# A change to a kernel

A Trainium2 kernel in raw Bass. Each change is traced through the code before it is run; then its result is given, and at the end why.

## The inputs

From the reference program:

~~~python
kernel_name = 'mk_adj_preln_d4_adj_r2_37c2c0'
~~~

The reference program's inputs, by name, type and shape:

~~~text
x: float32 [4096, 128]
adj: float32 [4096, 4096]
L0_gnn_W: float32 [128, 128]
L0_gnn_b: float32 [128]
L1_gnn_inlayer2: float32 [4096, 256]
L1_gnn_W1: float32 [128, 256]
L1_gnn_w2: float32 [128]
L1_gnn_b2: float32 []
L1_gnn_w3: float32 [128]
L1_gnn_b3: float32 []
L2_gnn_weight: float32 [128, 128]
L3_gnn_embed: float32 [128, 128]
L3_gnn_layer: float32 [256, 128]
L3_gnn_embed_bias: float32 [128]
L3_gnn_layer_bias: float32 [128]
~~~

## The kernel

This version passes the check below. Parts that the changes do not touch are left out, as marked.

~~~python
import itertools
from contextlib import ExitStack
import concourse.bass as bass
from concourse import mybir
F32 = mybir.dt.float32
F32R = mybir.dt.float32r
BF16 = mybir.dt.bfloat16
ALU = mybir.AluOpType
ACT = mybir.ActivationFunctionType
AX = mybir.AxisListType
P = 128
N = 4096
F = 128
TILES = N // P
R4 = 4
ROWS = R4 * P
BLOCKS = N // ROWS
QUARTERS = 4
QCOLS = N // QUARTERS
QT = QCOLS // P
HALF = N // 2
LAG = 3
BUFS = 4
STEPS = BLOCKS * TILES
TAKE_SUMS, STAGE, WEIGH = 3, 4, 5
TURN_H, EMBED_H, TAKE_PQ2, LOGS2, DOT2, TANH2, MOBIUS2, LOGS2B, LATE2 = 18, 20, 22, 21, 24, 28, 33, 39, 44
TAKE_PQ3, TANH3, W3, LOGS3, TANH3B, MOBIUS3 = 6, 11, 22, 15, 33, 39
LN_EPS = 1e-5
DEG_EPS = 1e-8
H_EPS = 1e-7
MAX_TANH = 1.0 - 1e-6
MASKED = -1e9
SLOPE = 0.01
SPARES = 12
ORDER0 = [0] + list(range(BLOCKS - 1, 0, -1))
RUNS = [(b, 0, R4 * b) for b in range(1, BLOCKS)] + [(b, R4 * b, TILES) for b in ORDER0]
BELOW = BLOCKS - 1
RUN_START = [sum(j2 - j1 for _, j1, j2 in RUNS[:r]) for r in range(len(RUNS) + 1)]
UNITS0 = [(b, c) for b in ORDER0 for c in range(R4 * b // QT, QUARTERS)]
L0_USES = len(UNITS0) // QUARTERS
POST0_STEPS = 11
POST0 = []
for _o in range(BLOCKS):
    POST0.append(max(RUN_START[BELOW + _o + 1] - RUN_START[BELOW] + LAG + 4, POST0[-1] + POST0_STEPS if POST0 else 0))
GROUPS = TILES // R4
ESTEPS = TILES * GROUPS
def build(nc, x_d, adj_d, w0_d, b0_d, in2_d, w1_d, w2_d, b2_d, w3_d, b3_d, wg2_d, emb_d, lay_d, eb_d, lb_d, out_d):
    ctx = ExitStack()
    with ctx:
        def sb(name, shape, dt=F32):
            return ctx.enter_context(nc.sbuf_tensor(name, shape, dt))
        def sem(name):
            return ctx.enter_context(nc.semaphore(name))
        X = sb("X", [P, TILES, F])
        H = sb("H", [P, TILES, F])
        YA = [sb("YA_hi", [P, TILES, F], F32R), sb("YA_lo", [P, TILES, F], F32R)]
        ring = sb("ring", [P, 4, N])
        quarter = [ring[:, c, :].rearrange("p (r m) -> p r m", r=R4) for c in range(QUARTERS)]
        xw = sb("xw", [P, R4, F])
        yw = sb("yw", [P, R4, F])
        hw = sb("hw", [P, R4, F])
        early = ExitStack()
        e_over = early.enter_context(nc.sbuf_tensor("e_over", [P, N], F32))
        early.close()
        early = ExitStack()
        ones = early.enter_context(nc.sbuf_tensor("ones", [P, P], F32))
        w2B = early.enter_context(nc.sbuf_tensor("w2B", [P, P], F32))
        u2B = early.enter_context(nc.sbuf_tensor("u2B", [P, 2 * F], F32))
        W1 = early.enter_context(nc.sbuf_tensor("W1", [P, 2 * F], F32))
        u3B = early.enter_context(nc.sbuf_tensor("u3B", [P, 2, P], F32))
        early.close()
        hv = sb("hv", [P, R4, F])
        tw = sb("tw", [P, R4, F])
        hT = tw[:, :, :].rearrange("p r n -> p (r n)")
        stage_hi = sb("stage_hi", [P, R4, F], F32R)
        stage_lo = sb("stage_lo", [P, R4, F], F32R)
        oT = [sb(f"oT{e}", [P, ROWS]) for e in range(2)]
        pq = sb("pq", [P, R4, 2 * F])
        sink = sb("sink", [P, R4, F], BF16)
        sink2 = sb("sink2", [P, R4, F], BF16)
        idf = sb("idf", [P, P])
        idr = sb("idr", [P, P], F32R)
        W0 = sb("W0", [P, F])
        W2 = sb("W2", [P, F])
        EL = sb("EL", [P, 2 * F])
        IL = sb("IL", [P, 2 * F])
        w23 = sb("w23", [P, 2])
        u23 = sb("u23", [P, 2, 2])
        b0B = sb("b0B", [P, F])
        eB = sb("eB", [P, F])
        lB = sb("lB", [P, F])
        b23 = sb("b23", [P, 2])
        y2 = sb("y2", [P, 2])
        nhalf = sb("nhalf", [P, TILES])
        half = sb("half", [P, R4])
# ... lines 96 to 102 left out
        nh2 = sb("nh2", [P, TILES])
        dpart = sb("dpart", [P, QUARTERS, R4])
        st = sb("st", [P, R4, 6])
        mv = sb("mv", [P, R4, 2])
# ... lines 107 to 130 left out
        in2T = early.enter_context(nc.sbuf_tensor("in2T", [P, 2, 2, ROWS], F32))
        products1 = early.enter_context(nc.sbuf_tensor("products1", [P, TILES // 2, 2 * F], BF16))
        early.close()
        early = ExitStack()
        ET = early.enter_context(nc.sbuf_tensor("ET", [P, BUFS, R4, P], F32))
        R = early.enter_context(nc.sbuf_tensor("R", [P, HALF], F32))
# ... lines 137 to 140 left out
        f2B = early.enter_context(nc.sbuf_tensor("f2B", [P, N], F32))
        e_beside = early.enter_context(nc.sbuf_tensor("e_beside", [P, N], F32))
        early.close()
        unwanted = e_beside[:, :].bitcast(BF16)
        LG = [e_beside[:, :], ring[:, 2, :], ring[:, 3, :], e_over[:, :]]
        YB = [sb("YB_hi", [P, TILES, F], F32R), sb("YB_lo", [P, TILES, F], F32R)]
        FEATURES = [YA, YA, YB]
        in2 = [H[:, :, :].rearrange("p (t k) f -> p t (k f)", k=2),
               e_beside[:, :].rearrange("p (t m) -> p t m", m=2 * F)]
        TP = [ctx.enter_context(nc.psum_tensor(f"TP{i}", [P, ROWS], F32)) for i in range(BUFS)]
        OT = [ctx.enter_context(nc.psum_tensor(f"OT{i}", [P, ROWS], F32)) for i in range(2)]
        PP = ctx.enter_context(nc.psum_tensor("PP", [P, 2, ROWS], F32))
        PQ = PP[:, :, :].rearrange("p a (r n) -> p (a r) n", n=2 * F)
        sums_in = sem("sums_in")
        consts_in = sem("consts_in")
        x_in = sem("x_in")
        in2_in = [sem(f"in2_in{i}") for i in range(4)]
# ... lines 158 to 172 left out
        f_copied = sem("f_copied")
        summed = sem("summed")
        summed_act = sem("summed_act")
        part_kept = sem("part_kept")
        deg_ready = sem("deg_ready")
# ... lines 178 to 189 left out
        yhi_ready = sem("yhi_ready")
# ... lines 191 to 215 left out
        hT_turned = sem("hT_turned")
        hT_ready = sem("hT_ready")
# ... lines 218 to 239 left out
        il_ready = sem("il_ready")
        x_final = sem("x_final")
        stored = sem("stored")
        block = ctx.enter_context(nc.Block())
        ROWTILE_USES = BLOCKS + L0_USES
        QUARTER_USES = [None,
                        [ROWTILE_USES + TILES // 2] * 2 + [ROWTILE_USES] * 2,
                        [ROWTILE_USES + BLOCKS + TILES // 2] * 2 + [ROWTILE_USES + BLOCKS] * 2]
        SUMS_DMAS, CONST_DMAS = 5, 8
        PER2 = 63
        PER3 = 47
        def tiles_of(t, s):
            return t[:, bass.ds(s * R4, R4), :]
        def cols_of(t, s):
            return t[:, bass.ds(s * R4, R4)]
        def per_row(t):
            return t.rearrange("p (r o) -> p r o", o=1).to_broadcast([P, R4, F])
        def per_col(t):
            return t.rearrange("p (o n) -> p o n", o=1).to_broadcast([P, R4, F])
        def spare_column(e):
            return (spare[:, e, i:i + 1] for i in itertools.cycle(range(SPARES)))
        def part_of(b):
            return H[:, b * R4:(b + 1) * R4, :].rearrange("p r n -> p (r n)")
        def run_of_block(s):
            return s - 1
        def column_blocks_below(s, c):
            return min(max(R4 * s - QT * c, 0), QT)
        def settle(carrier, s, value):
            eng, carry = carrier
            eng.wait_ge(s, value)
            if not isinstance(value, int):
                carry()
        def blocks_loop(eng, body):
            body(0, True)
            with eng.Fori(1, BLOCKS // 2) as q:
                body(q, False)
        @block.sync
        def _(sp):
            def load(s, c):
                sp.dma_start(quarter[c], adj_d[bass.ds(s * ROWS, ROWS), c * QCOLS:(c + 1) * QCOLS]
                             .rearrange("(r p) m -> p r m", p=P)).then_inc(adj_in[c], 16)
            def load_pass(base, after):
                for c in range(QUARTERS):
                    after(c)
                    load(0, c)
                with sp.Fori(1, BLOCKS) as s:
                    for c in range(QUARTERS):
                        sp.wait_ge(turned, s * TILES + (base - TILES + QT * (c + 1)))
                        load(s, c)
            def quarter_used(s, c):
                if s == 0:
                    sp.wait_ge(summed, c + 1)
                elif c % 2 == 0:
                    sp.wait_ge(summed, QUARTERS + (s - 1) * 2 + c // 2 + 1)
                else:
                    sp.wait_ge(summed_act, (s - 1) * 2 + c // 2 + 1)
                if column_blocks_below(s, c):
                    sp.wait_ge(turned, RUN_START[run_of_block(s)] + QT * c + column_blocks_below(s, c))
            for i in range(4):
                sp.dma_start(in2[i // 2][:, (i % 2) * 2 * R4:(i % 2 + 1) * 2 * R4, :],
                             in2_d[i * 2 * ROWS:(i + 1) * 2 * ROWS, :].rearrange("(t p) m -> p t m", p=P))\
                    .then_inc(in2_in[i], 16)
            for c in range(QUARTERS):
                load(0, c)
                if c == 1:
                    sp.dma_start(X[:, :, :], x_d.rearrange("(t p) f -> p t f", p=P)).then_inc(x_in, 16)
            for s in range(1, BLOCKS):
                for c in range(QUARTERS):
                    quarter_used(s - 1, c)
                    load(s, c)
            unit_end = [RUN_START[BELOW + ORDER0.index(b)] + QT * (c + 1) - R4 * b for b, c in UNITS0]
            for n, (b, c) in enumerate(UNITS0):
                slot = n % QUARTERS
                if n < QUARTERS:
                    quarter_used(BLOCKS - 1, slot)
                else:
                    sp.wait_ge(turned, unit_end[n - QUARTERS])
                first = max(b * ROWS - c * QCOLS, 0)
                sp.dma_start(quarter[slot][:, :, first:QCOLS],
                             adj_d[b * ROWS:(b + 1) * ROWS, c * QCOLS + first:(c + 1) * QCOLS]
                             .rearrange("(r p) m -> p r m", p=P)).then_inc(adj_in[slot], 16)
            for e in range(2):
                sp.wait_ge(turned, unit_end[len(UNITS0) - QUARTERS + e])
                sp.dma_start(ring[:, e, :], adj_d[e * P:(e + 1) * P, :]).then_inc(adj_in[e], 16)
            with sp.Fori(1, TILES // 2) as u:
                for e in range(2):
                    sp.wait_ge(multiplied, u * 4 + (2 * e - 2))
                    sp.dma_start(ring[:, e, :], adj_d[bass.ds(u * (2 * P) + e * P, P), :]).then_inc(adj_in[e], 16)
            def after_layer1(c):
                if c < 2:
                    sp.wait_ge(multiplied, 2 * (TILES - 2 + c + 1))
                else:
                    sp.wait_ge(et_turned, ESTEPS - GROUPS * (4 - c))
            load_pass(STEPS, after_layer1)
            load_pass(2 * STEPS, lambda c: sp.wait_ge(turned, 2 * STEPS - TILES + QT * (c + 1)))
            out_v = out_d.rearrange("(t p) f -> p t f", p=P)
            for s in range(BLOCKS):
                sp.wait_ge(x_final, s + 1)
                sp.dma_start(out_v[:, s * R4:(s + 1) * R4, :], X[:, s * R4:(s + 1) * R4, :]).then_inc(stored, 16)
            sp.wait_ge(stored, 16 * BLOCKS)
        @block.tensor
        def _(pe):
# ... lines 342 to 366 left out
            def turn(p, s, j):
                c = j // QT
                if j % QT == 0:
                    pe.wait_ge(adj_in[c], s * 16 + 16 * (QUARTER_USES[p][c] + 1))
                for r in range(R4):
                    mm = pe.transpose(TP[j % BUFS][:, r * P:(r + 1) * P],
                                      quarter[c][:, r, (j % QT) * P:(j % QT + 1) * P], idf[:, :])
                mm.then_inc(turned, 1)
            def product(p, s, e, j, first_block):
# ... lines 376 to 394 left out
            def weigh(p, s, e):
# ... lines 396 to 401 left out
                else:
                    if not (p == 1 and isinstance(s, int) and s == 0):
                        pe.wait_ge(pq_ready, s + (p - 1) * BLOCKS)
                for r in range(R4):
# ... lines 406 to 411 left out
            def turn_h(s):
                pe.wait_ge(hw_ready, s + 1)
                for r in range(R4):
                    mm = pe.transpose(PP[:, 1, r * P:(r + 1) * P], hw[:, r, :], idf[:, :])
                mm.then_inc(hT_turned, 1)
            def embed_h(s):
                pe.wait_ge(hT_ready, s + 1)
                for r in range(R4):
                    mm = pe.matmul(PQ[:, r, :], hT[:, r * P:(r + 1) * P], EL[:, :], start=True, stop=True)
                mm.then_inc(pq_done, 1)
            def stages(p, block_of, j):
                s, e = block_of
                if j == WEIGH:
                    weigh(p, s, e)
                if p == 1 and j == TURN_H:
                    turn_h(s)
                if p == 1 and j == EMBED_H:
                    embed_h(s)
            def gcn_pass(p):
                def body(q, first):
                    for k in range(2 * TILES):
                        e, j = divmod(k, TILES)
                        turn(p, q * 2 + e, j)
                        if k >= LAG:
                            e2, j2 = divmod(k - LAG, TILES)
                            product(p, q * 2 + e2, e2, j2, first and e2 == 0)
                        elif not first:
                            product(p, q * 2 - 1, 1, TILES + k - LAG, False)
                        elif p == 2:
                            product(1, BLOCKS - 1, 1, TILES + k - LAG, False)
                        if first and e == 0:
# ... lines 443 to 451 left out
            def turn0(k, r, j):
# ... lines 453 to 456 left out
                else:
                    slot, uses = UNITS0.index((b, c)) % QUARTERS, BLOCKS + UNITS0.index((b, c)) // QUARTERS
                if j % QT == 0 or j == j1:
                    pe.wait_ge(adj_in[slot], 16 * (uses + 1))
                for i in range(R4):
                    mm = pe.transpose(TP[k % BUFS][:, i * P:(i + 1) * P],
                                      quarter[slot][:, i, (j % QT) * P:(j % QT + 1) * P], idf[:, :])
                mm.then_inc(turned, 1)
            def product0(k, r, j):
                b, j1, j2 = RUNS[r]
                if j == j1:
                    if r < 2:
                        pe.wait_ge(f_copied, BLOCKS)
                    elif r < BELOW + 2:
                        pe.wait_ge(part_kept, r - 1)
                    else:
# ... lines 473 to 486 left out
            pe.wait_ge(ident_r, 1)
            pe.wait_ge(consts_in, 16 * CONST_DMAS)
            steps = [(r, j) for r, (_, j1, j2) in enumerate(RUNS) for j in range(j1, j2)]
            for k, (r, j) in enumerate(steps):
# ... lines 491 to 493 left out
                if k - RUN_START[BELOW] + 2 in POST0:
                    o = POST0.index(k - RUN_START[BELOW] + 2)
                    weigh(0, o, o % 2)
            for k in range(STEPS - LAG, STEPS):
                product0(k, *steps[k])
            weigh(0, BLOCKS - 1, (BLOCKS - 1) % 2)
            def turn_e(t, i, g):
                if g % (GROUPS // 2) == 0:
                    pe.wait_ge(exp_done, t * 2 + (g // (GROUPS // 2) + 1))
                for k in range(R4):
                    mm = pe.transpose(TP[g % BUFS][:, k * P:(k + 1) * P],
                                      LG[i % 4][:, (g * R4 + k) * P:(g * R4 + k + 1) * P], idf[:, :])
                mm.then_inc(et_turned, 1)
# ... lines 507 to 517 left out
                    mm = pe.matmul(OT[i // R4][:, r * P:(r + 1) * P], ET[:, g % BUFS, k, :], H[:, g * R4 + k, :],
                                   start=(g == 0 and k == 0), stop=(g == GROUPS - 1 and k == R4 - 1))
                mm.then_inc(et_used, 1)
            def attend(q, first):
                for i in range(2 * R4):
                    for g in range(GROUPS):
                        turn_e(q * 8 + i, i, g)
                        i2, g2 = (i, g - 2) if g >= 2 else (i - 1, g + GROUPS - 2)
                        if i2 >= 0:
                            product_e(q * 8 + i2, q * 2 + i2 // R4, i2, g2, first and i2 == 0, first)
                        elif not first:
                            product_e(q * 8 - 1, q * 2 - 1, 7, g2, False, False)
            blocks_loop(pe, attend)
            for g in range(GROUPS - 2, GROUPS):
                product_e(TILES - 1, BLOCKS - 1, 7, g, False, False)
            gcn_pass(1)
            gcn_pass(2)
        @block.scalar
        def _(act):
            act_spare = spare_column(0)
            act_carry = (act, lambda: act.activation(next(act_spare), nhalf[:, 0:1], ACT.Copy))
            column, row = (lambda d: d.rearrange("(n a) -> n a", a=1)), (lambda d: d.rearrange("(a n) -> a n", a=1))
            for dst, src in ((W1, w1_d), (w23[:, 0:1], column(w2_d)), (w23[:, 1:2], column(w3_d)),
                             (b23[:, 0:1], row(b2_d).to_broadcast([P, 1])),
                             (b23[:, 1:2], row(b3_d).to_broadcast([P, 1]))):
                act.dma_start(dst[:, :], src).then_inc(sums_in, 16)
            for dst, src in ((W0, w0_d), (W2, wg2_d), (EL[:, 0:F], emb_d), (EL[:, F:2 * F], lay_d[0:F, :]),
                             (IL[:, F:2 * F], lay_d[F:2 * F, :]), (b0B, row(b0_d).to_broadcast([P, F])),
                             (eB, row(eb_d).to_broadcast([P, F])), (lB, row(lb_d).to_broadcast([P, F]))):
                act.dma_start(dst[:, :], src).then_inc(consts_in, 16)
            act.wait_ge(ident, 2)
            act.activation(idr[:, :], idf[:, :], ACT.Copy).then_inc(ident_r, 1)
            act.wait_ge(consts, 5)
            act.wait_ge(sums_in, 16 * SUMS_DMAS)
            act.activation(w2B[:, :], ones[:, :], ACT.Copy, scale=w23[:, 0:1]).then_inc(w2_spread, 1)
            act.wait_ge(u_done, 1)
            act.activation(u2B[:, :], PP[:, 0, 0:2 * F], ACT.Copy).then_inc(u2_copied, 1)
            act.activation(u23[:, :, :].rearrange("p a b -> p (a b)"), PP[:, 1, 0:4], ACT.Copy).then_inc(u_copied, 1)
            act.wait_ge(u_copied, 1)
            act.wait_ge(consts, 5)
            act.activation(u3B[:, 0, :], ones[:, :], ACT.Copy, scale=u23[:, 0, 1:2])
            act.activation(u3B[:, 1, :], ones[:, :], ACT.Copy, scale=u23[:, 1, 1:2]).then_inc(u_spread, 1)
            for s in range(BLOCKS):
                e = s % 2
                for k in range(2):
                    act.wait_ge(in2_turned, s * 2 + (k + 1))
                    act.activation(in2T[:, e, k, :], TP[2 * e + k][:, :], ACT.Copy).then_inc(in2_copied, 1)
                act.wait_ge(f_done, s + 1)
                act.activation(f2B[:, s * ROWS:(s + 1) * ROWS], OT[e][:, :], ACT.Identity, bias=b23[:, 1:2])\
                   .then_inc(f_copied, 1)
            act.wait_ge(consts_in, 16 * CONST_DMAS)
            act.activation(sink[:, 0, :], eB[:, :], ACT.Square, accum_out=y2[:, 0:1]).then_inc(y2_done, 1)
            act.wait_ge(y2_done, 1)
            act.activation(sink[:, 1, :], lB[:, :], ACT.Square, accum_out=y2[:, 1:2]).then_inc(y2_done, 1)
            def row_sum(s, c, r):
                if c == 1 and r == 0:
                    act.wait_ge(deg_ready, s)
                if r == 0:
                    act.wait_ge(adj_in[c], 16 * (s + 1))
                n = (c // 2) * R4 + r
                ins = act.activation(unwanted[:, n * QCOLS:(n + 1) * QCOLS], quarter[c][:, r, :], ACT.Copy,
                                     accum_out=dpart[:, c, r:r + 1])
                if r == R4 - 1:
                    ins.then_inc(summed_act, 1)
            def split_hi0(k):
                act.wait_ge(turned, k + 1)
                if k < BUFS:
                    act.wait_ge(f_done, BLOCKS)
                else:
                    act.wait_ge(spent, k - BUFS + 1)
                act.activation(hi[:, k % BUFS, :], TP[k % BUFS][:, :], ACT.Copy).then_inc(hi_done, 1)
            def keep_part(r):
                act.wait_ge(spent, RUN_START[r + 1])
                act.activation(part_of(RUNS[r][0]), OT[r % 2][:, :], ACT.Copy).then_inc(part_kept, 1)
            def bend(t, i, c):
                half_of = slice(c * HALF, (c + 1) * HALF)
                act.activation(LG[i % 4][:, half_of], f2B[:, half_of], ACT.Relu, bias=mf1[:, bass.ds(t, 1)],
                               scale=SLOPE - 1.0).then_inc(bent, 1)
            act.wait_ge(mf1_ready, 1)
            for s in range(1, BLOCKS):
                r = run_of_block(s)
                for c in range(QUARTERS):
                    for i in range(QT):
                        if i < column_blocks_below(s, c):
                            split_hi0(RUN_START[r] + c * QT + i)
                        if r and c * QT + i == LAG:
                            keep_part(r - 1)
                        if c % 2 and i % 2:
                            row_sum(s, c, i // 2)
            act.wait_ge(summed_act, 2 * (BLOCKS - 1))
            for c in range(2):
                bend(0, 0, c)
            for k in range(RUN_START[BELOW], STEPS):
                split_hi0(k)
                if k == RUN_START[BELOW] + LAG:
                    keep_part(BELOW - 1)
            def split_hi(p, s, j, first):
                act.wait_ge(turned, s * TILES + (p * STEPS + j + 1))
                if first and j < BUFS and p == 1:
                    act.wait_ge(et_used, ESTEPS)
                else:
                    act.wait_ge(spent, s * TILES + (p * STEPS + j - BUFS + 1))
                act.activation(hi[:, j % BUFS, :], TP[j % BUFS][:, :], ACT.Copy).then_inc(hi_done, 1)
            def take_sums(p, s, e):
                act.wait_ge(spent, s * TILES + (p * STEPS + TILES))
                act.activation(oT[e][:, :], OT[e][:, :], ACT.Copy).then_inc(oT_ready, 1)
            def squares(src, dst, ready, part=None):
                for r in range(R4) if part is None else (2 * part, 2 * part + 1):
                    ins = act.activation(sink[:, r, :], src[:, r, 0:F], ACT.Square, accum_out=dst[:, r:r + 1])
                if part != 0:
                    ins.then_inc(ready, 1)
            def take_hT(s):
                act.wait_ge(hT_turned, s + 1)
                act.activation(hT, PP[:, 1, :], ACT.Copy).then_inc(hT_ready, 1)
            def take_pq(p, s):
                if p == 1:
                    act.wait_ge(pq_done, s + 1)
                else:
                    act.wait_ge(post_done, s + (2 * BLOCKS + 1))
                if not (p == 1 and isinstance(s, int) and s == 0):
                    act.wait_ge(pq_used, s + (p - 1) * BLOCKS)
                    if p == 1:
                        act.wait_ge(q_kept, s)
                    else:
                        act.wait_ge(q_kept, BLOCKS)
                act.activation(pq[:, :, :], PQ[:, :, :], ACT.Copy).then_inc(pq_ready, 1)
            def logs(n):
                act.wait_ge(nrm_ready, n)
                act.activation(ln1[:, :], nrc[:, :], ACT.Ln, bias=1.0)
                act.activation(ln2[:, :], nrc[:, :], ACT.Ln, bias=1.0, scale=-1.0).then_inc(ln_ready, 1)
            def tanh(n):
                act.wait_ge(nth_ready, n)
                act.activation(th[:, :], nth[:, :], ACT.Tanh).then_inc(th_ready, 1)
            L2_LOGS, L2_TANHS = 2 * BLOCKS, BLOCKS
            def post2(s, j):
                if j == TURN_H - 1:
                    act.wait_ge(hw_ready, s + 1)
                    squares(hw, sq1, sq1_ready, 0)
                if j == TURN_H:
                    squares(hw, sq1, sq1_ready, 1)
                if j == TURN_H + 1:
                    take_hT(s)
                if j == TAKE_PQ2:
                    take_pq(1, s)
                if j == TAKE_PQ2 + 1:
                    act.wait_ge(pq_ready, s + 1)
                    squares(pq, sq2, sq2_ready, 0)
                if j == TAKE_PQ2 + 2:
                    squares(pq, sq2, sq2_ready, 1)
                if j == LOGS2:
                    logs(s * 2 + 1)
                if j == TANH2:
                    tanh(s + 1)
                if j == MOBIUS2 + 3:
                    act.wait_ge(mixed, s + 1)
                    squares(hv, sq3, sq3_ready, 0)
                if j == MOBIUS2 + 4:
                    squares(hv, sq3, sq3_ready, 1)
                if j == LOGS2B:
                    logs(s * 2 + 2)
            def post3(s, j):
# ... lines 679 to 696 left out
            def gcn_pass(p):
                def stages(p, s, e, j):
                    if j == TAKE_SUMS:
                        take_sums(p, s, e)
                    (None, post2, post3)[p](s, j)
                def body(q, first):
                    for k in range(2 * TILES):
                        e, j = divmod(k, TILES)
                        split_hi(p, q * 2 + e, j, first and e == 0)
                        if not first:
                            stages(p, q * 2 + (e - 2), e, TILES + j)
                        if not (first and e == 0):
# ... lines 709 to 721 left out
            def exps(t, i, c):
                lg = LG[i % 4][:, c * HALF:(c + 1) * HALF]
                act.wait_ge(m_ready, t + 1)
                act.activation(lg, lg, ACT.Exp, bias=negm[:, i % 4:i % 4 + 1],
                               accum_out=rsum[:, i // R4, c, i % R4:i % R4 + 1]).then_inc(exp_done, 1)
            def take_e(t, g, first_tile):
                act.wait_ge(et_turned, t * GROUPS + (g + 1))
                if first_tile and g < BUFS:
                    act.wait_ge(spent, STEPS)
                else:
                    act.wait_ge(et_used, t * GROUPS + (g - BUFS + 1))
                act.activation(ET[:, g % BUFS, :, :].rearrange("p k m -> p (k m)"), TP[g % BUFS][:, :], ACT.Copy)\
                   .then_inc(et_copied, 1)
            def beside(t, i, first_tile, parts):
                for g in range(GROUPS):
                    if g % 2 == 0:
                        parts[g // 2]()
                    take_e(t, g, first_tile)
# ... lines 740 to 742 left out
                    def bend_part(c):
                        if not first:
                            settle(act_carry, et_turned, t * GROUPS + ((c + 1) * (GROUPS // 2) - 4 * GROUPS))
                        elif i == 3:
                            act.wait_ge(post_done, BLOCKS)
                        elif i > 3:
                            act.wait_ge(et_turned, (i - 4) * GROUPS + (c + 1) * (GROUPS // 2))
                        elif i:
                            act.wait_ge(turned, STEPS)
                        bend(t, i, c)
# ... lines 753 to 774 left out
        def _(dve):
            dve_spare = spare_column(1)
            dve_carry = (dve, lambda: dve.memset(next(dve_spare), 0.0))
            def ln_sums(prep, s, part):
                if part == 0:
                    dve.wait_ge(x_new, s + (prep * BLOCKS + 1))
                for r in (2 * part, 2 * part + 1):
                    ins = dve.bn_stats(st[:, r, :], xw[:, r, :])
                if part:
                    ins.then_inc(bn_stat, 1)
            def ln_variance(prep, s):
                n = s + (prep * BLOCKS + 1)
                settle(dve_carry, bn_stat, n)
                for r in range(R4):
                    ins = dve.bn_aggr(mv[:, r, :], st[:, r, :])
                ins.then_inc(bn_agg, 1)
                dve.wait_ge(bn_agg, n)
                dve.tensor_scalar(ve[:, :], mv[:, :, 1], LN_EPS, None, ALU.add).then_inc(var_ready, 1)
            def ln_scale(prep, s, part):
                if part == 0:
                    dve.wait_ge(rstd_ready, s + (prep * BLOCKS + 1))
                for r in (2 * part, 2 * part + 1):
                    ins = dve.tensor_scalar(yw[:, r, :], xw[:, r, :], mv[:, r, 0:1], rs[:, r:r + 1],
                                            ALU.subtract, ALU.mult)
                if part:
                    ins.then_inc(normed, 1)
            def ln_relu(prep, s, b):
                dve.wait_ge(normed, s + (prep * BLOCKS + 1))
                if prep == 1:
                    dve.tensor_scalar(tiles_of(H, b), yw[:, :, :], 0.0, None, ALU.max).then_inc(h_ready, 1)
                elif prep == 3:
                    dve.tensor_scalar(hw[:, :, :], yw[:, :, :], 0.0, None, ALU.max).then_inc(hw_ready, 1)
                else:
                    dve.tensor_scalar(tiles_of(YA[0], s), yw[:, :, :], 0.0, None, ALU.max).then_inc(yhi_ready, 1)
            def ln_lo(prep, s):
                dve.wait_ge(yhi_ready, s + (prep // 2 * BLOCKS + 1))
                dve.scalar_tensor_tensor(out=tiles_of(YA[1], s), in0=yw[:, :, :], scalar=0.0,
                                         in1=tiles_of(YA[0], s).bitcast(F32), op0=ALU.max, op1=ALU.subtract)\
                   .then_inc(y_ready, 1)
            def keep_x(prep, s):
                dve.tensor_scalar(tiles_of(X, s), xw[:, :, :], 1.0, None, ALU.mult).then_inc(x_kept, 1)
            def stage(p, s):
                dve.wait_ge(spent, s * TILES + p * STEPS)
                dve.tensor_scalar(stage_hi[:, :, :], tiles_of(YA[0], s).bitcast(F32), 1.0, None, ALU.mult)
                dve.tensor_scalar(stage_lo[:, :, :], tiles_of(YA[1], s).bitcast(F32), 1.0, None, ALU.mult)\
                   .then_inc(staged, 1)
            dve.wait_ge(u2_copied, 1)
            for t in range(TILES):
                if t % (2 * R4) == 0:
                    dve.wait_ge(in2_in[t // (2 * R4)], 16)
                if t == TILES // 2:
                    dve.wait_ge(f1_summed, 1)
                ins = dve.tensor_tensor_reduce(products1[:, t % (TILES // 2), :], in2[t // 16][:, t % 16, :], u2B[:, :], 1.0, 0.0,
                                               ALU.mult, ALU.add, f1[:, t:t + 1])
                if t % (TILES // 2) == TILES // 2 - 1:
                    ins.then_inc(f1_summed, 1)
            dve.wait_ge(f1_summed, 2)
            dve.wait_ge(sums_in, 16 * SUMS_DMAS)
# ... lines 833 to 836 left out
            def row_sum(s, c, r):
                if c == 0 and r == 0 and s:
                    dve.wait_ge(deg_ready, s)
                if r == 0:
                    dve.wait_ge(adj_in[c], 16 * (s + 1))
                ins = dve.tensor_reduce(dpart[:, c, r:r + 1], quarter[c][:, r, :], AX.X, ALU.add)
                if r == R4 - 1:
                    ins.then_inc(summed, 1)
            def split_lo0(k):
                dve.wait_ge(hi_done, k + 1)
                dve.tensor_tensor(lo[:, k % BUFS, :], TP[k % BUFS][:, :], hi[:, k % BUFS, :].bitcast(F32),
                                  ALU.subtract).then_inc(lo_done, 1)
            def features0(s, j):
                if j < 2:
                    ln_scale(0, s, j)
                if j == 2:
                    ln_relu(0, s, s)
                if j == 3:
                    ln_lo(0, s)
            def norm0(s, j):
                if j == 0:
                    if s:
                        dve.wait_ge(y_ready, s)
                    dve.tensor_copy(xw[:, :, :], tiles_of(X, s)).then_inc(x_new, 1)
                if j in (1, 2):
                    ln_sums(0, s, j - 1)
                if j == 3:
                    ln_variance(0, s)
            for s in range(BLOCKS):
                for c in range(QUARTERS):
                    for i in range(QT):
                        if i < column_blocks_below(s, c):
                            split_lo0(RUN_START[run_of_block(s)] + c * QT + i)
                        if i % 2 and (c % 2 == 0 or s == 0):
                            row_sum(s, c, i // 2)
                        if i % 2 and c == 1 and s:
                            features0(s - 1, i // 2)
                        if i % 2 and c == 3:
                            norm0(s, i // 2)
                if s:
                    dve.wait_ge(summed_act, 2 * s)
                dve.wait_ge(summed, QUARTERS + 2 * s)
                dve.tensor_reduce(deg[:, s * R4:(s + 1) * R4], dpart[:, :, :].rearrange("p c r -> p r c"), AX.X,
                                  ALU.add).then_inc(deg_ready, 1)
            dve.wait_ge(consts_in, 16 * CONST_DMAS)
            def split_lo(p, s, j):
                dve.wait_ge(hi_done, s * TILES + (p * STEPS + j + 1))
                dve.tensor_tensor(lo[:, j % BUFS, :], TP[j % BUFS][:, :], hi[:, j % BUFS, :].bitcast(F32),
                                  ALU.subtract).then_inc(lo_done, 1)
            def xw_free(prep, s):
                if not (prep == 1 and isinstance(s, int) and s == 0):
                    dve.wait_ge(x_kept, s + (prep - 1) * BLOCKS)
            def take_sums0(o):
                r, b = BELOW + o, ORDER0[o]
                dve.wait_ge(spent, RUN_START[r + 1])
                if b:
                    dve.wait_ge(part_kept, b)
                    ins = dve.tensor_tensor(oT[o % 2][:, :], OT[r % 2][:, :], part_of(b), ALU.add)
                else:
                    ins = dve.tensor_scalar(oT[o % 2][:, :], OT[r % 2][:, :], 1.0, None, ALU.mult)
                ins.then_inc(oT_ready, 1)
            def post0(o, j):
                b = ORDER0[o]
                if j == 0:
# ... lines 901 to 903 left out
                    else:
                        dve.wait_ge(h_ready, o)
                    dve.tensor_tensor(yw[:, :, :], PP[:, 0, :].rearrange("p (r n) -> p r n", r=R4),
                                      per_row(cols_of(d0, b)), ALU.mult).then_inc(scaled, 1)
                if j == 1:
                    dve.wait_ge(scaled, o + 1)
                    dve.tensor_tensor(yw[:, :, :], yw[:, :, :], per_col(b0B[:, :]), ALU.add).then_inc(biased0, 1)
                if j == 2:
                    dve.wait_ge(biased0, o + 1)
                    xw_free(1, o)
                    dve.scalar_tensor_tensor(out=xw[:, :, :], in0=yw[:, :, :], scalar=0.0, in1=tiles_of(X, b),
                                             op0=ALU.max, op1=ALU.add).then_inc(x_new, 1)
                norm_steps(1, o, j - 3, b)
# ... lines 917 to 929 left out
            def post2(s, j):
                if j == WEIGH + 2:
                    dve.wait_ge(post_done, s + (BLOCKS + 1))
                    dve.scalar_tensor_tensor(out=yw[:, :, :], in0=PP[:, 0, :].rearrange("p (r n) -> p r n", r=R4),
                                             scalar=0.0, in1=per_row(cols_of(d2, s)), op0=ALU.max, op1=ALU.mult)\
                       .then_inc(scaled, 1)
                if j == WEIGH + 3:
                    dve.wait_ge(scaled, s + (BLOCKS + 1))
                    xw_free(3, s)
                    dve.tensor_tensor(xw[:, :, :], yw[:, :, :], tiles_of(X, s), ALU.add).then_inc(x_new, 1)
                norm_steps(3, s, j - (WEIGH + 4))
                if j in (DOT2, DOT2 + 1):
                    bias_dot(pq, eB, pq_ready, s + 1, j - DOT2)
                if j == DOT2 + 2:
                    dve.wait_ge(sq1_ready, s + 1)
                    dve.tensor_scalar(tiles_of(H, s), pq[:, :, F:2 * F], 1.0, None, ALU.mult).then_inc(q_kept, 1)
                    dve.tensor_scalar(cols_of(nh2, s), sq1[:, :], 1.0, None, ALU.mult).then_inc(nh2_kept, 1)
                mobius(pq[:, :, 0:F], eB, s, s + 1, pq_used, j - MOBIUS2)
                late2(s, j - LATE2)
            def bias_dot(src, bias, ready, n, part):
                if part == 0:
                    dve.wait_ge(ready, n)
                for r in (2 * part, 2 * part + 1):
                    ins = dve.tensor_tensor_reduce(sink2[:, r, :], src[:, r, 0:F], bias[:, :], 1.0, 0.0, ALU.mult,
                                                   ALU.add, dot[:, r:r + 1])
                if part:
                    ins.then_inc(dot_ready, 1)
            def mobius(src, bias, s, n, used, j):
                dst = hv if used is not None else yw
                if j == 0:
                    dve.wait_ge(mix_ready, n)
                    dve.tensor_tensor(dst[:, :, :], src, per_row(al[:, :]), ALU.mult)\
                       .then_inc(used if used is not None else w_scaled, 1)
                if j == 1:
                    dve.tensor_tensor(tw[:, :, :], per_col(bias[:, :]), per_row(be[:, :]), ALU.mult)\
                       .then_inc(bias_scaled, 1)
                if j == 2:
                    dve.wait_ge(bias_scaled, n)
                    dve.tensor_tensor(dst[:, :, :], dst[:, :, :], tw[:, :, :], ALU.add).then_inc(mixed, 1)
            def late2(s, j):
                if j == 0:
                    dve.wait_ge(s_ready, s + 1)
                    dve.tensor_tensor(tw[:, :, :], hv[:, :, :], per_row(sc1[:, :]), ALU.mult).then_inc(y3_scaled, 1)
                if j == 1:
                    dve.wait_ge(y3_scaled, s + 1)
                    dve.tensor_scalar(tiles_of(YB[0], s), tw[:, :, :], 1.0, None, ALU.mult).then_inc(yhi_ready, 1)
                if j == 2:
                    dve.wait_ge(yhi_ready, s + (2 * BLOCKS + 1))
                    dve.tensor_tensor(tiles_of(YB[1], s), tw[:, :, :], tiles_of(YB[0], s).bitcast(F32),
                                      ALU.subtract).then_inc(y_ready, 1)
            def post3(s, j):
# ... lines 981 to 986 left out
                if j == W3 + 2:
                    dve.wait_ge(pq_used, s + (BLOCKS + 1))
                    dve.tensor_tensor(hv[:, :, :], hv[:, :, :], tw[:, :, :], ALU.add).then_inc(w_ready, 1)
                if j in (W3 + 4, W3 + 5):
                    bias_dot(hv, lB, w_ready, s + 1, j - (W3 + 4))
                mobius(hv[:, :, :], lB, s, s + (BLOCKS + 1), None, j - MOBIUS3)
                if j == MOBIUS3 + 3:
                    dve.wait_ge(mixed, s + (BLOCKS + 1))
                    dve.tensor_tensor(tiles_of(X, s), yw[:, :, :], tiles_of(X, s), ALU.add).then_inc(x_final, 1)
            def gcn_pass(p):
                post = (None, post2, post3)[p]
# ... lines 998 to 1056 left out
            def take_attention(s, e, j):
# ... lines 1058 to 1065 left out
                if j == 1:
                    dve.wait_ge(l1_taken, s + 1)
                    xw_free(2, s)
                    dve.tensor_tensor(xw[:, :, :], yw[:, :, :], tiles_of(X, s), ALU.add).then_inc(x_new, 1)
                norm_steps(2, s, j - 2)
            def attend(q, first):
# ... lines 1072 to 1087 left out
        def _(pool):
            pool_spare = spare_column(2)
            def idle():
                return pool.tensor_tensor(next(pool_spare), half[:, 0:1], half[:, 0:1], ALU.add)
# ... lines 1092 to 1102 left out
            pool.wait_ge(consts, 5)
            pool.tensor_copy(IL[:, 0:F], idf[:, :]).then_inc(il_ready, 1)
            def root(prep, s):
                n = s + (prep * BLOCKS + 1)
                pool.wait_ge(var_ready, n)
                if prep != 2:
                    pool.tensor_tensor(rs[:, :], ve[:, :], nhalf[:, 0:R4], ALU.pow).then_inc(rstd_ready, 1)
                else:
                    pool.tensor_tensor(ps[:, 0, :], ve[:, :], nhalf[:, 0:R4], ALU.pow).then_inc(pow_done, 1)
                    settle(pool_carry, pow_done, s + 1)
                    pool.tensor_tensor(rs[:, :], ps[:, 0, :], cols_of(d2, s), ALU.mult).then_inc(rstd_ready, 1)
# ... lines 1114 to 1128 left out
            def add_f2(t, i):
                for c in range(2):
                    half_of = slice(c * HALF, (c + 1) * HALF)
                    pool.wait_ge(bent, t * 2 + (c + 1))
                    pool.tensor_tensor(LG[i % 4][:, half_of], LG[i % 4][:, half_of], f2B[:, half_of], ALU.add)\
                        .then_inc(bent_added, 1)
# ... lines 1135 to 1145 left out
            class Chain:
                def __init__(self, base):
                    self.base, self.n = base, 0
                def then(self, ins):
                    ins.then_inc(pool_step, 1)
                    self.n += 1
                    pool.wait_ge(pool_step, self.base + self.n)
                def tt(self, out, a, b, op):
                    self.then(pool.tensor_tensor(out, a, b, op))
                def ts(self, out, a, s1, s2, op0, op1=ALU.bypass):
                    idle()
                    self.then(pool.tensor_scalar(out, a, s1, s2, op0, op1) if s2 is not None
                              else pool.tensor_scalar(out, a, s1, None, op0))
            def bounded_norm(ch, out, square, scale=None):
                ch.tt(out, square, half[:, :], ALU.pow)
                if scale is not None:
                    ch.tt(out, out, scale, ALU.mult)
                ch.ts(out, out, H_EPS, None, ALU.max)
# ... lines 1164 to 1211 left out
            def post2(s):
                root(3, s)
                settle(pool_carry, sq1_ready, s + 1)
                ch = Chain(s * PER2)
                bounded_norm(ch, nrm[:, :], sq1[:, :])
                log_map(ch, sc0[:, :], s * 2 + 1)
                mix(ch, sq2[:, :], y2[:, 0:1], sc0[:, :], s + 1, s + 1, s + 1)
                settle(pool_carry, sq3_ready, s + 1)
                bounded_norm(ch, nrm[:, :], sq3[:, :])
                log_map(ch, sc1[:, :], s * 2 + 2)
                idle().then_inc(s_ready, 1)
                assert ch.n == PER2, ch.n
# ... lines 1224 to 1247 left out
_INS = ['x', 'adj', 'L0_gnn_W', 'L0_gnn_b', 'L1_gnn_inlayer2', 'L1_gnn_W1', 'L1_gnn_w2', 'L1_gnn_b2', 'L1_gnn_w3',
        'L1_gnn_b3', 'L2_gnn_weight', 'L3_gnn_embed', 'L3_gnn_layer', 'L3_gnn_embed_bias', 'L3_gnn_layer_bias']
def kernel(**inputs):
# ... lines 1251 to 1256 left out
    for name in _INS:
# ... lines 1258 to 1261 left out
        args.append(nc.dram_tensor(f"in_{name}_dram", a.shape, _mybir.dt.from_np(a.dtype), kind="ExternalInput").ap())
    out = nc.dram_tensor("out_0_dram", (4096, 128), _mybir.dt.float32, kind="ExternalOutput").ap()
# ... lines 1264 to 1267 left out
~~~

## The check

Each version is built for the chip and then run in the instruction-level simulator with its race detector on. The run must end, and the outputs must be finite and agree with the reference within bounds. A version can fail by a data race, a semaphore race, a deadlock, NaN or inf, wrong values, a read of memory that it has not written, or a refusal by the build. The simulator fills memory that was never written with NaN and refuses most reads of bytes that still belong to an earlier tile.

## Change 1, to the kernel above

~~~diff
--- before.py
+++ after.py
@@ -23,7 +23,7 @@
 BUFS = 4
 STEPS = BLOCKS * TILES
 TAKE_SUMS, STAGE, WEIGH = 3, 4, 5
-TURN_H, EMBED_H, TAKE_PQ2, LOGS2, DOT2, TANH2, MOBIUS2, LOGS2B, LATE2 = 18, 20, 22, 21, 24, 28, 33, 39, 44
+TURN_H, EMBED_H, TAKE_PQ2, LOGS2, DOT2, TANH2, MOBIUS2, LOGS2B, LATE2 = 18, 20, 22, 21, 24, 28, 33, 39, 49
 TAKE_PQ3, TANH3, W3, LOGS3, TANH3B, MOBIUS3 = 6, 11, 22, 15, 33, 39
 LN_EPS = 1e-5
 DEG_EPS = 1e-8
@@ -38,6 +38,7 @@
 RUN_START = [sum(j2 - j1 for _, j1, j2 in RUNS[:r]) for r in range(len(RUNS) + 1)]
 UNITS0 = [(b, c) for b in ORDER0 for c in range(R4 * b // QT, QUARTERS)]
 L0_USES = len(UNITS0) // QUARTERS
+ACT_SUMS_MORE = 8
 POST0_STEPS = 11
 POST0 = []
 for _o in range(BLOCKS):
@@ -258,8 +259,16 @@
             return t.rearrange("p (o n) -> p o n", o=1).to_broadcast([P, R4, F])
         def spare_column(e):
             return (spare[:, e, i:i + 1] for i in itertools.cycle(range(SPARES)))
+        def column(d):
+            return d.rearrange("(n a) -> n a", a=1)
+        def row(d):
+            return d.rearrange("(a n) -> a n", a=1)
         def part_of(b):
             return H[:, b * R4:(b + 1) * R4, :].rearrange("p r n -> p (r n)")
+        def on_act(s, c):
+            return s > 0 and (c % 2 == 1 or (c == 2 and s >= ACT_SUMS_MORE))
+        ACT_QUARTERS = [(s, c) for s in range(BLOCKS) for c in range(QUARTERS) if on_act(s, c)]
+        DVE_QUARTERS = [(s, c) for s in range(BLOCKS) for c in range(QUARTERS) if not on_act(s, c)]
         def run_of_block(s):
             return s - 1
         def column_blocks_below(s, c):
@@ -287,12 +296,10 @@
                         sp.wait_ge(turned, s * TILES + (base - TILES + QT * (c + 1)))
                         load(s, c)
             def quarter_used(s, c):
-                if s == 0:
-                    sp.wait_ge(summed, c + 1)
-                elif c % 2 == 0:
-                    sp.wait_ge(summed, QUARTERS + (s - 1) * 2 + c // 2 + 1)
+                if on_act(s, c):
+                    sp.wait_ge(summed_act, ACT_QUARTERS.index((s, c)) + 1)
                 else:
-                    sp.wait_ge(summed_act, (s - 1) * 2 + c // 2 + 1)
+                    sp.wait_ge(summed, DVE_QUARTERS.index((s, c)) + 1)
                 if column_blocks_below(s, c):
                     sp.wait_ge(turned, RUN_START[run_of_block(s)] + QT * c + column_blocks_below(s, c))
             for i in range(4):
@@ -303,6 +310,10 @@
                 load(0, c)
                 if c == 1:
                     sp.dma_start(X[:, :, :], x_d.rearrange("(t p) f -> p t f", p=P)).then_inc(x_in, 16)
+            for dst, src in ((W0, w0_d), (W2, wg2_d), (EL[:, 0:F], emb_d), (EL[:, F:2 * F], lay_d[0:F, :]),
+                             (IL[:, F:2 * F], lay_d[F:2 * F, :]), (b0B, row(b0_d).to_broadcast([P, F])),
+                             (eB, row(eb_d).to_broadcast([P, F])), (lB, row(lb_d).to_broadcast([P, F]))):
+                sp.dma_start(dst[:, :], src).then_inc(consts_in, 16)
             for s in range(1, BLOCKS):
                 for c in range(QUARTERS):
                     quarter_used(s - 1, c)
@@ -536,15 +547,10 @@
         def _(act):
             act_spare = spare_column(0)
             act_carry = (act, lambda: act.activation(next(act_spare), nhalf[:, 0:1], ACT.Copy))
-            column, row = (lambda d: d.rearrange("(n a) -> n a", a=1)), (lambda d: d.rearrange("(a n) -> a n", a=1))
             for dst, src in ((W1, w1_d), (w23[:, 0:1], column(w2_d)), (w23[:, 1:2], column(w3_d)),
                              (b23[:, 0:1], row(b2_d).to_broadcast([P, 1])),
                              (b23[:, 1:2], row(b3_d).to_broadcast([P, 1]))):
                 act.dma_start(dst[:, :], src).then_inc(sums_in, 16)
-            for dst, src in ((W0, w0_d), (W2, wg2_d), (EL[:, 0:F], emb_d), (EL[:, F:2 * F], lay_d[0:F, :]),
-                             (IL[:, F:2 * F], lay_d[F:2 * F, :]), (b0B, row(b0_d).to_broadcast([P, F])),
-                             (eB, row(eb_d).to_broadcast([P, F])), (lB, row(lb_d).to_broadcast([P, F]))):
-                act.dma_start(dst[:, :], src).then_inc(consts_in, 16)
             act.wait_ge(ident, 2)
             act.activation(idr[:, :], idf[:, :], ACT.Copy).then_inc(ident_r, 1)
             act.wait_ge(consts, 5)
@@ -570,12 +576,15 @@
             act.wait_ge(y2_done, 1)
             act.activation(sink[:, 1, :], lB[:, :], ACT.Square, accum_out=y2[:, 1:2]).then_inc(y2_done, 1)
             def row_sum(s, c, r):
+                n = ACT_QUARTERS.index((s, c))
+                if n > 1 and r == 0:
+                    act.wait_ge(summed_act, n - 1)
                 if c == 1 and r == 0:
                     act.wait_ge(deg_ready, s)
                 if r == 0:
                     act.wait_ge(adj_in[c], 16 * (s + 1))
-                n = (c // 2) * R4 + r
-                ins = act.activation(unwanted[:, n * QCOLS:(n + 1) * QCOLS], quarter[c][:, r, :], ACT.Copy,
+                region = n % 2 * R4 + r
+                ins = act.activation(unwanted[:, region * QCOLS:(region + 1) * QCOLS], quarter[c][:, r, :], ACT.Copy,
                                      accum_out=dpart[:, c, r:r + 1])
                 if r == R4 - 1:
                     ins.then_inc(summed_act, 1)
@@ -602,9 +611,9 @@
                             split_hi0(RUN_START[r] + c * QT + i)
                         if r and c * QT + i == LAG:
                             keep_part(r - 1)
-                        if c % 2 and i % 2:
+                        if on_act(s, c) and i % 2:
                             row_sum(s, c, i // 2)
-            act.wait_ge(summed_act, 2 * (BLOCKS - 1))
+            act.wait_ge(summed_act, len(ACT_QUARTERS))
             for c in range(2):
                 bend(0, 0, c)
             for k in range(RUN_START[BELOW], STEPS):
@@ -867,15 +876,15 @@
                     for i in range(QT):
                         if i < column_blocks_below(s, c):
                             split_lo0(RUN_START[run_of_block(s)] + c * QT + i)
-                        if i % 2 and (c % 2 == 0 or s == 0):
+                        if i % 2 and not on_act(s, c):
                             row_sum(s, c, i // 2)
                         if i % 2 and c == 1 and s:
                             features0(s - 1, i // 2)
                         if i % 2 and c == 3:
                             norm0(s, i // 2)
                 if s:
-                    dve.wait_ge(summed_act, 2 * s)
-                dve.wait_ge(summed, QUARTERS + 2 * s)
+                    dve.wait_ge(summed_act, sum(b <= s for b, _ in ACT_QUARTERS))
+                dve.wait_ge(summed, sum(b <= s for b, _ in DVE_QUARTERS))
                 dve.tensor_reduce(deg[:, s * R4:(s + 1) * R4], dpart[:, :, :].rearrange("p c r -> p r c"), AX.X,
                                   ALU.add).then_inc(deg_ready, 1)
             dve.wait_ge(consts_in, 16 * CONST_DMAS)
~~~

### Trace

1. Hunks in order.
 - `LATE2` goes from 44 to 49. It places `late2` (DVE), which touches `hv`, `sc1`, `tw`, `YB`, `s_ready`, `y3_scaled`, `yhi_ready` and `y_ready`.
 - `ACT_SUMS_MORE = 8` is added.
 - `column`, `row`, `on_act`, `ACT_QUARTERS` and `DVE_QUARTERS` are added at builder scope.
 - `quarter_used` (SP) takes its thresholds on `summed` and `summed_act` from the lists.
 - The eight constant loads (`W0`, `W2`, `EL`, `IL`, `b0B`, `eB`, `lB`; `consts_in`) move from the ACT queue to the SP queue.
 - ACT `row_sum` gets a new self-wait on `summed_act` and a new scratch index `region`.
 - The ACT and DVE call conditions, and the totals awaited before `bend` and the degree reduce, use the lists.

2. `on_act`: `BLOCKS` = 4096/512 = 8, so s runs 0..7 and `s >= ACT_SUMS_MORE` is never true. The predicate is therefore `s > 0` with c odd. `ACT_QUARTERS` is (1,1),(1,3),(2,1),…,(7,3), 14 entries, and the index of (s,c) is (s-1)*2 + c//2. `DVE_QUARTERS` holds (0,0)..(0,3) and then (1,0),(1,2),…: 18 entries, with index 4+(s-1)*2+c//2 for s>0.

3. `quarter_used`: (0,2) waits `summed` ≥ 3; (4,2) waits 4+6+1+1 = 12; (7,3) waits `summed_act` ≥ 14. The old formulas give 3, 4+3*2+1+1 = 12 and 6*2+1+1 = 14, so nothing moves. The degree waits for s=3 are `summed_act` ≥ 6 and `summed` ≥ 10, against the old 2*3 and 4+6. `len(ACT_QUARTERS)` is 14 = 2*(8-1).

4. ACT `row_sum`: n%2 equals c//2, so `region` runs over the old eight slices of `unwanted`. Can the new wait stall? For n = 2 it asks `summed_act` ≥ 1, and for n = 13 it asks ≥ 12. Quarters 0..n-1 have been issued earlier on the same queue, each carrying its own increment, so n arrive with no help from this instruction. The wait also orders the reuse of the scratch region two quarters later.

5. Constant loads on SP: do they stand behind a wait that needs them? They follow the four unguarded `load(0, c)`, the X load and the in2 loads, with no `wait_ge` before them. Eight increments of 16 reach 128, which is `16 * CONST_DMAS`. ACT waits for 128 before reading `eB`; PE waits before its main sequence; DVE waits before `gcn_pass`-era reads. The Trainium skill's DMA page warns that intermediate counts prove nothing when DMAs share a semaphore; here the full sum is awaited. The sources are the builder's arguments. `row` is a closure defined ahead of `@block.sync`, and ACT still finds `column` and `row` in the enclosing scope. Do the destinations lie under an early tensor? `e_over` is 16 KiB placed over `hv`, `tw`, `stage_hi`, `stage_lo` (2 KiB each), the two `oT` (4 KiB) and `pq` (4 KiB), which is exactly 16 KiB. `W0` and the others come later, so an earlier or later landing hits no early data.

6. `LATE2`: `stages` in ACT is called with block q*2+e-2 at TILES+j, so late steps of block s run beside the early steps of block s+1. TILES = 32. Old late2 steps 44, 45, 46 are steps 12, 13, 14 of block s+1. New ones 49, 50, 51 are steps 17, 18, 19. The DVE body of `gcn_pass` and `norm_steps` are left out; the printed constants share this step count.

7. Which buffers does `late2` hold? It writes `tw` at its first step (`dve.tensor_tensor(tw[:, :, :], hv[:, :, :], ...)`), reads it for `YB[0]` at the second, and reads it for `YB[1]` at the third. Who else uses `tw`? `hT = tw[:, :, :].rearrange("p r n -> p (r n)")` is the same 2 KiB per partition. ACT writes it in `take_hT`: `act.activation(hT, PP[:, 1, :], ACT.Copy)`, at `TURN_H + 1` = 19 of block s+1. PE reads it in `embed_h` at step 20.

8. What orders DVE's last read of `tw` for block s before ACT's write for block s+1? `take_hT(s+1)` waits `hT_turned` ≥ s+2. That comes from `turn_h(s+1)`, which waits `hw_ready` ≥ s+2. DVE raises `hw_ready` in `ln_relu(3, s+1)`. Under the old constant the three `late2` instructions at 12..14 could stand ahead of that relu in DVE order.

9. Where can the relu sit? ACT at step `TURN_H - 1` = 17 waits `hw_ready` for block s+1, before it issues `split_hi` for column 18. DVE's `split_lo` for column 18 waits `hi_done` for that split. A relu behind column 18's split on DVE would lock both engines, so it is issued before that. The normalisation starts at `j - (WEIGH + 4)`, that is step 9; sums, variance, scale and relu fit before 17. Hence the new third `late2` instruction, at step 19 on DVE, comes after the relu whose `hw_ready` releases the ACT write.

10. Is there a second path that makes ACT wait for DVE? ACT's `split_hi` at column 19 waits `spent` for j - BUFS + 1 = 16, so products through column 15, hence `lo_done` through column 15. PE at step 18 has issued products through column 15 (`LAG` = 3). Both leave DVE anywhere after column 15's split, short of steps 17..19. ACT's other waits around there are `hw_ready`, `hT_turned` and `turned`; none names `y3_scaled`, `yhi_ready` or `y_ready`.

11. Could Pool close it? Pool runs `root(3, s+1)` after `s_ready` of block s. This bounds Pool's values, yet `late2` itself is a DVE consumer of `s_ready`, and nothing on Pool waits for it. So ACT's write of `hT` for block s+1 is unordered with DVE's reads of `tw` at 50 and 51, and with its write at 49. On values: ACT may replace `tw` before `YB[1]` is taken, or DVE may overwrite `hT` before PE's `embed_h`.

12. Does the situation really occur? Block 0's late steps fall in block 1's steps 17..19, inside the loop, and it repeats for each following block. `hv` is safe: DVE waits `y3_scaled`, raised by the instruction that reads `hv`, before the next block's `mobius` writes it at step 33. Completion of the last block's steps needs at most step 51, below 2*TILES = 64.

13. Weighing: the row-sum rewrite is inert and the moved loads are fully awaited. The moved `late2` lets `tw` on DVE meet `hT` on ACT with no semaphore path between them. Wrong values could follow, but the unordered pair is met first by the detector. The forecast is a data race in the layer-2 pass; the remaining doubt is the unseen DVE loop body.

Verdict before the run: it fails with a data race (chance of passing: 6 in 100).

### Result

The version failed with a data race.

~~~text
RaceCondition: Single-core race (core 0)
WRITE(tw) without proper synchronization with prior op READ(tw) which is DVE instruction #1419, but this WRITE is only synchronized with DVE instructions through #1415.
Prior Instruction I-11845 : DVE TensorScalarPtr out=[dt.float32r@YB_hi_set:R[DVE_tmp_11843][[4096, 128], [1, 512]]] in=[dt.float32@tw_set:[[512, 128], [1, 512]], 1] op0=AluOpType.mult reverse0=False op1=AluOpType.bypass reverse1=False apply_transpose=False is_tensor_scalar_addr=False is_scalar_tensor_tensor=False is_tensor_tensor_scan=False negate_second_output=False  update:S[yhi_ready]++1
Current Instruction I-8796 : ACT Activation wait:S[hT_turned]>=R[Activation_tmp_8656] out=[dt.float32@tw_set:[[512, 128], [1, 512]]] in=[dt.float32@PP_set+512:[[1024, 128], [1, 512]], 0, 1, 0] func=ActivationFunctionType.Copy  update:S[hT_ready]++1
~~~

## Trying a fix

Steps 8, 9 and 11 found it. DVE #1419 (I-11845, `YB_hi`, `yhi_ready`) is `late2`'s second instruction; the ACT write (I-8796) is `take_hT`, whose `hT_turned` wait covers DVE only through #1415. The repair must put `late2` before the relu's `hw_ready`; `LATE2` alone moved it.

~~~diff
--- before.py
+++ after.py
@@ -24,5 +24,5 @@
 STEPS = BLOCKS * TILES
 TAKE_SUMS, STAGE, WEIGH = 3, 4, 5
-TURN_H, EMBED_H, TAKE_PQ2, LOGS2, DOT2, TANH2, MOBIUS2, LOGS2B, LATE2 = 18, 20, 22, 21, 24, 28, 33, 39, 49
+TURN_H, EMBED_H, TAKE_PQ2, LOGS2, DOT2, TANH2, MOBIUS2, LOGS2B, LATE2 = 18, 20, 22, 21, 24, 28, 33, 39, 44
 TAKE_PQ3, TANH3, W3, LOGS3, TANH3B, MOBIUS3 = 6, 11, 22, 15, 33, 39
 LN_EPS = 1e-5
~~~

At 44 the three `late2` instructions return to steps 12 to 14 of the next block, where the passing version ordered them before `take_hT` through `hw_ready` and `hT_turned`. No count or buffer changes. The row-sum lists and the constant loads on SP stay; their thresholds equal the old ones, and 128 on `consts_in` is still awaited in full. What remains is a second fault in those parts that this race hid, which looks unlikely. Chance of passing: 94 in 100.

The patched version passed the check.

The run confirms that the race is gone with `LATE2` at 44; the patched version was not run on a chip. The patch cures the fault, and gives up the later `late2`. "The repair must put `late2` before the relu's `hw_ready`" is too strong: a wait in `take_hT` on block s-1's `y_ready` would order it too, though that was not run and whether it could stall rests on the left-out DVE body. The forecast's ordering leans on the left-out `norm_steps`. The kept hunks passed together; no run tested one alone.

## Why change 1 failed

The deciding rule, on the Trainium skill's big-picture page, is that engines synchronise only through semaphores and that unsynced access to the same memory is a real hazard. `hT` is a view of `tw`, so an ACT write and a DVE read of it need such a path. Before the change, the path was `hw_ready` and `hT_turned`, with `late2` likely ahead of the relu. A chip could take altered `tw` into `YB` (not run).

The trace in hindsight. Steps 6, 8, 9 and 11 decided it, and they hold: the cause is the one reported. The pair in the message is the read at step 50 of block s against the write at step 19 of block s+1, since 50-32 = 18. The register in the ACT wait agrees with step 12's "inside the loop".

Steps 6, 9 and 10 leaned on the left-out DVE body and `norm_steps`, and step 11 on Pool lines partly left out. The result settles that no hidden wait orders the read. The message does not name the write at 49 or the read at 51, so those are only likely unordered. The row-sum lists and the moved loads stand unchanged in the patched version. Step 13's "inert" holds for the counts and the scratch regions; the rewrite does add the self-wait that step 4 describes.

To carry over. When a stage constant moves a step of a software pipeline, list every view of the buffers it touches, and check that a chain of semaphore waits still orders the moved accesses against every conflicting access on another engine, the next block's included.
